# A change to a kernel

A Trainium2 kernel in raw Bass. Each change is traced through the code before it is run; then its result is given, and at the end why.

## The inputs

From the reference program:

~~~python
kernel_name = 'mk_adaln_attn_ffn_d1_seqx_r8_b8c92d'
~~~

The reference program's inputs, by name, type and shape:

~~~text
x: float32 [128, 32, 512]
cond_128: float32 [128, 128]
fside_S_0: float32 [32]
L0_cond_W0: float32 [128, 128]
L0_cond_b0: float32 [128]
L0_cond_W1: float32 [128, 128]
L0_cond_b1: float32 [128]
L0_cond_W2: float32 [128, 8]
L0_cond_b2: float32 [8]
L0_cond_weight: float32 [8, 32, 32, 1]
L0_cond_bias_k: float32 [8, 32]
L0_attn_in_proj_w: float32 [10304, 512]
L0_attn_conv_weight: float32 [6144, 4]
L0_attn_conv_bias: float32 [6144]
L0_attn_dt_bias: float32 [64]
L0_attn_A_log: float32 [64]
L0_attn_D: float32 [64]
L0_attn_norm_weight: float32 [4096]
L0_attn_out_proj_w: float32 [512, 4096]
L0_cond2_weight: float32 [32, 8, 9]
L0_cond2_c_weight: float32 [32, 128]
L0_ffn_qweight: int32 [8, 512, 16]
L0_ffn_lut4: float32 [512, 16]
L0_ffn_lut8: float32 [512, 256]
L0_ffn_bias: float32 [512]
~~~

## The kernel

This version passes the check below. Parts that the changes do not touch are left out, as marked.

~~~python
from contextlib import ExitStack
import concourse.bass as bass
from concourse import mybir
F32 = mybir.dt.float32
F32R = mybir.dt.float32r
I32 = mybir.dt.int32
U8 = mybir.dt.uint8
U16 = mybir.dt.uint16
ALU = mybir.AluOpType
ACT = mybir.ActivationFunctionType
AX = mybir.AxisListType
ds = bass.ds
P = 128
NB, L, DM = 128, 32, 512
TOK = NB * L
BLK = 512
NBLK = TOK // BLK
TT = BLK // P
BT = P // L
KC = DM // P
H, HP, NS, G = 64, 64, 128, 8
INNER = H * HP
GN = G * NS
CONV = INNER + 2 * GN
HG = H // G
GI = INNER // G
CT = GI // P
TAPS = 4
# ... lines 29 to 31 left out
OT = DM // P
NIT = G * NBLK
# ... lines 34 to 36 left out
R = 4
NQ = (KW - 1 + R - 1) // R + 1
MW = P + NQ - 1
CG = 8
# ... lines 41 to 46 left out
NCV = 2 + CT
NPJ_ALL = NCV + CT
NWC = NCV + CT + KC
SEGB = TT * HG * L // 512
# ... lines 51 to 56 left out
RAW_AT = TOP - 4 * (TOK + 2 * TT * DM)
WT_BYTES = 4 * NPJ_ALL * 2 * DM
HT_BYTES = 4 * 2 * KC * BLK
W4_AT = 0
X2P_AT = W4_AT + 4 * OT * DM
X2_AT = X2P_AT + 4 * (BLK // L) * MW
CTX_AT = X2_AT + 4 * TT * DM
# ... lines 64 to 67 left out
class Places:
    def __init__(self, nc, at, end):
        self.nc, self.at, self.end = nc, at, end
    def take(self, name, shape, dt=F32):
        self.at = (self.at + 31) // 32 * 32
        t = self.nc.alloc_sbuf_tensor_at(name, shape, dt, offset=self.at)
# ... lines 74 to 83 left out
def next_place(nc):
    return (nc.sbuf_base + 31) // 32 * 32
def same_line(nc, sb, name, partner):
    gap = (partner - next_place(nc)) % LINE
    if gap:
        sb(name, [P, gap // 4])
# ... lines 90 to 96 stand in the diff
    def sem(name):
        return ctx.enter_context(nc.semaphore(name))
    sb = Places(nc, sh.stage_at, sh.wot_at).take
    cond = sb("cond", [NB, 128])
    cond_t = sb("cond_t", [128, NB])
    cw = sb("cw", [L, 128])
# ... lines 103 to 123 left out
    bits = Places(nc, sh.wot_at, sh.wnext_at).take("bits", [P, 8, OT, DM], U8)
    w4 = Places(nc, sh.wnext_at, sh.wnext_at + 4 * OT * DM).take("w4", [P, OT, DM])
    ht = [Places(nc, sh.gy_at, sh.gy_at + HT_BYTES).take("ht_out", [P, 2, KC, BLK], F32R), sh.ht]
    over_segr = Places(nc, sh.segr_at, sh.segr_at + 4 * 2 * TT * HG * L)
    leaf = [over_segr.take(f"leaf4_{n}", [P, DM]) for n in range(3)]
    sp_e = over_segr.take("sp_e", [P, 2 * TT * H])
    raw = [nc.alloc_sbuf_tensor_at(f"raw{n}", [P, DM], F32, offset=TOP + 4 * DM * (2 * n + 1)) for n in range(NPJ_ALL)]
    turned = Places(nc, sh.wnext_at + 8 * DM, sh.wnext_at + 16 * DM).take("turned", [P, 2, L // 2, L])
    experts = Places(nc, sh.dtx_at, sh.dtx_at + 4 * L * L).take("experts", [NEXP, L * L])
    over_dtx = Places(nc, sh.dtx_at, sh.dtx_at + 4 * TT * GI)
    dt_v = over_dtx.take("dt_v", [H, 2, BLK])
# ... lines 135 to 141 left out
    wdt = Places(nc, sh.segr_at + 12 * DM, sh.segr_at + 16 * DM).take("wdt", [H, DM])
    aggb_row = Places(nc, sh.acc_at, sh.acc_at + 16 * BLK).take("aggb_row", [2, 4 * BLK], F32R)
    p_mlp, p_wdt = sh.bank[4:6]
    p_h = sh.bank[2:4] + sh.bank[0:2]
    p_agg = sh.bank[0:2]
    p_dt = sh.bank[6:8]
# ... lines 148 to 186 left out
    sh.s_mixed = s_lo
    sh.s_turned = s_wps
# ... lines 189 to 194 left out
    def high_of(n):
        if n < NPJ_ALL:
            return sh.wt[:, n, 0, :, :].rearrange("p k c -> p (k c)"), sh.bank[TURN[n]][:, :]
        k = n - NPJ_ALL
        return sh.wot[:, 0, :, k * P:(k + 1) * P], sh.bank[TURN[n]][:, :].rearrange("p (c d) -> p c d", c=CT)
# ... lines 200 to 204 left out
    def copy_block(copy, c, lo, hi):
        rows = slice(c * L, (c + 1) * L)
        return copy(mix[rows, lo:hi, c * L:(c + 1) * L], turned[rows, :, :, lo:hi].rearrange("p u o t -> p t (u o)"))
# ... lines 208 to 210 left out
    def act_copy(act):
        return lambda dst, src: act.activation(dst, src, ACT.Copy)
    def by_position(plane):
        return plane.rearrange("p t (w s k) -> p t w k s", s=8, k=4)
    def sync_part(sp):
# ... lines 216 to 226 left out
        for u in range(2):
            sp.sem_inc(s_hst[u], 16)
# ... lines 229 to 235 left out
        rows = sh.aggb_d.rearrange("h b o -> h (b o)")
        w_v = a["L0_cond2_weight"].rearrange("(q o) i k -> q i o k", o=CG)
        for s in range(R):
            for q in range(L // CG):
                lo = s * L + q * CG
                sp.dma_start(sh.cbn[lo:lo + CG, :, :], w_v[q]).then_inc(sh.s_cbn, 16)
# ... lines 242 to 247 left out
        for j in range(NBLK):
# ... lines 249 to 252 left out
            if j == 1:
                lo = block_at(4)
                sp.dma_start(aggb_row[:, 0:2 * BLK].bitcast(F32), rows[:, lo * BLK:(lo + 2) * BLK]).then_inc(s_row[1], 16)
            if j == 3:
                for place in (6, 7):
                    lo = block_at(place)
                    sp.dma_start(aggb_row[:, (place - 4) * BLK:(place - 3) * BLK].bitcast(F32), rows[:, lo * BLK:(lo + 1) * BLK]).then_inc(s_row[2], 16)
# ... lines 260 to 266 left out
    def gpsimd_part(pool):
        pool.memset(sh.ident[:, :], 0.0).then_inc(s_const, 1)
        pool.wait_ge(s_const, 1)
        pool.affine_select(out=sh.ident[:, :], in_=sh.ident[:, :], compare_op=ALU.not_equal, fill=1.0,
# ... lines 271 to 298 left out
    def tensor_part(pe):
        def turn(n):
# ... lines 301 to 306 left out
            for k in range(KC):
                ins = pe.transpose(sh.bank[TURN[n]][:, k * P:(k + 1) * P], raw_chunk(n)[:, k * P:(k + 1) * P], sh.ident[:, :])
            ins.then_inc(s_wps, 1)
        def warm(times, where=p_wdt):
            for _ in range(times):
                pe.transpose(where[:, 0:P], sh.ident[:, :], sh.ident[:, :])
# ... lines 313 to 315 left out
        pe.transpose(p_mlp[:, 0:NB], cond[:, :], sh.ident[:, :])
        pe.transpose(p_mlp[:, NB:NB + L], cw[:, :], sh.ident[0:L, 0:L]).then_inc(s_pe, 1)
# ... lines 318 to 333 left out
        pe.transpose(p_agg[0][0:NEXP, 0:NB], att[:, :], sh.ident[:, :]).then_inc(s_pe, 1)
# ... lines 335 to 346 left out
        def bias_row(j, k, last=False):
            if not last:
                pe.wait_ge(s_lo, KC * j + k + 1)
            ins = pe.matmul(p_h[k][:, :], ones_row[:, :], aggb_row[:, j % 4 * BLK:(j % 4 + 1) * BLK],
                            start=not last, stop=last, skip_group_check=True)
            if last:
# ... lines 353 to 369 left out
        def turn_dt(jj):
# ... lines 371 to 375 left out
            for u in range(2):
                for t in range(TT):
                    ins = pe.transpose(p_dtT[jj % 2][:, (TT * u + t) * H:(TT * u + t + 1) * H], dt_v[:, u, t * P:(t + 1) * P],
                                       sh.ident[0:H, 0:H])
# ... lines 380 to 388 left out
        for k in range(KC):
            bias_row(0, k, last=True)
        pe.wait_ge(s_wdt, 16)
        for k in range(KC):
            ins = pe.transpose(p_wdt[:, k * H:(k + 1) * H], wdt[:, k * P:(k + 1) * P], sh.ident[0:H, 0:H])
# ... lines 394 to 397 left out
        for jj in range(NBLK // 2):
            j = 2 * jj
            if jj:
# ... lines 401 to 403 left out
                elif jj == 2:
# ... lines 405 to 407 left out
                elif jj == 3:
# ... lines 409 to 447 left out
    def scalar_part(act):
# ... lines 449 to 455 left out
        def weight_high(n):
            act.wait_ge(s_wps, n + 1)
            dst, src = high_of(n)
            act.activation(dst, src, ACT.Copy).then_inc(s_whi, 1)
# ... lines 460 to 466 left out
        act.dma_start(wdt[:, :], a["L0_attn_in_proj_w"][INNER + CONV:INNER + CONV + H, :]).then_inc(s_wdt, 16)
        act.wait_ge(s_dve, 9)
        for h in range(2):
            act.dma_start(aggb_row[h:h + 1, :].bitcast(F32), aggb[block_at(0) * (BLK // L):(block_at(3) + 1) * (BLK // L), h, :].bitcast(F32)).then_inc(s_row[0], 16)
# ... lines 471 to 479 left out
        act.activation(sh.mask_gtr[:, :], sh.mask_gt[:, :], ACT.Copy).then_inc(s_neg, 1)
# ... lines 481 to 488 left out
        def softplus_log(jj):
# ... lines 490 to 494 left out
            act.activation(sp_e[:, :], sp_e[:, :], ACT.Exp, scale=-1.0).then_inc(s_dtexp, 1)
            act.wait_ge(s_dtexp, 2 * jj + 1)
            act.activation(sp_e[:, :], sp_e[:, :], ACT.Ln, bias=1.0).then_inc(s_dtexp, 1)
        def high(j, k):
# ... lines 499 to 501 left out
            act.activation(ht[j % 2][:, 0, k, :], p_h[k][:, :], ACT.Copy).then_inc(s_hi, 1)
        def low_plane(b):
            act.activation(sh.low_bits[:, b, :, :].rearrange("p t (w k s) -> p t w k s", s=8, k=4), by_position(bits[:, b, :, :]),
                           ACT.Copy).then_inc(s_plane, 1)
        for jj in range(NBLK // 2):
# ... lines 507 to 520 left out
            else:
                act.wait_ge(s_pe, 9)
                act.activation(wdt_t[:, 0, :, :].rearrange("p k h -> p (k h)"), p_wdt[:, 0:KC * H], ACT.Copy).then_inc(s_act, 1)
# ... lines 524 to 527 left out
                act.activation(sh.mask0[:, :, :].rearrange("p t (w k s) -> p t w k s", s=8, k=4), by_position(bits[:, 0, :, :]), ACT.Copy,
                               scale=-1.0).then_inc(s_plane, 1)
# ... lines 530 to 534 left out
            elif jj == 1:
# ... lines 536 to 543 left out
            if jj == 2:
                act.wait_ge(s_bits, 4)
                act.activation(sh.hi[:, :, :].rearrange("p t (w k s) -> p t w k s", s=8, k=4), by_position(bits[:, 4, :, :]),
                               ACT.Copy).then_inc(s_plane, 1)
# ... lines 548 to 552 left out
            elif jj == 1:
# ... lines 554 to 561 left out
    def vector_part(dve):
        bit_words = bits[:, :, :, :].rearrange("p n t i -> p (n t i)").bitcast(I32)
        WORDS = OT * DM // 4
# ... lines 565 to 570 left out
        def make_lut_differences(lut):
            pair = lut[:, :, :].rearrange("p t (c u) -> p t c u", u=2).bitcast(I32)
            dve.tensor_tensor(pair[:, :, :, 1], pair[:, :, :, 1], pair[:, :, :, 0], ALU.bitwise_xor).then_inc(s_lutx, 1)
# ... lines 574 to 586 left out
        dve.sem_inc(s_lo, KC)
# ... lines 588 to 658 left out
        def decode(jj):
            def pair(n, dst, done=0):
                if NW4 * jj + done:
                    dve.wait_ge(s_w4, NW4 * jj + done)
                dve.tensor_scalar(dst.bitcast(I32), sh.mask0[:, jj, :], lut4[:, jj, 2 * n + 1:2 * n + 2].bitcast(I32),
                                  lut4[:, jj, 2 * n:2 * n + 1].bitcast(I32), ALU.bitwise_and, ALU.bitwise_xor).then_inc(s_w4, 1)
            def join(b, dst, src, done):
                if jj == 0:
                    dve.wait_ge(s_plane, b + 1)
                dve.wait_ge(s_w4, NW4 * jj + done)
                dve.copy_predicated(dst, sh.low_bits[:, b, jj, :], src).then_inc(s_w4, 1)
# ... lines 670 to 674 left out
            la, (lb, lc, ld) = w4[:, jj, :], [x[:, :] for x in leaf]
            pair(0, la)
            pair(1, lb)
# ... lines 678 to 681 left out
            pair(2, lc)
# ... lines 683 to 686 left out
            join(1, la, lb, 2)
            pair(3, ld)
            next_low(1)
            pair(4, lb, 4)
            join(1, lc, ld, 5)
            pair(5, ld, 7)
            next_low(2)
            join(2, la, lc, 7)
            if jj == 1:
                join_high_bits()
            elif jj == OT - 1:
                next_low(3)
            pair(6, lc, 9)
            join(1, lb, ld, 8)
            if jj < OT - 1:
                next_low(3)
            pair(7, ld, 11)
# ... lines 704 to 706 left out
            join(1, lc, ld, 12)
# ... lines 708 to 710 left out
            join(2, lb, lc, 13)
            if jj < OT - 1:
                next_low(5)
            join(3, la, lb, 14)
# ... lines 715 to 726 left out
def attend_part(nc, a, sh, ctx):
    def sem(name):
        return ctx.enter_context(nc.semaphore(name))
    place = Places(nc, next_place(nc), RAW_AT)
    sb = place.take
    sh.stage_at = place.at
    stage = [sb(f"stage{n}", [P, DM]) for n in range(NSTAGE)]
    wt, ht, acc = sh.wt, sh.ht, sh.acc
    sh.wot_at = place.at
    wot = sb("wot", [P, 2, CT, DM], F32R)
    sh.wnext_at = place.at
    wnext = sb("wnext", [P, 2, 2, DM], F32R)
    cvw = sb("cvw", [P, NCV, TAPS])
    cvb = sb("cvb", [P, NCV])
    dsk = sb("dsk", [P, CT])
    nw = sb("nw", [P, CT])
    xc, z, y = sh.xc, sh.z, sh.y
    adt = sb("adt", [P, TT, HG])
    adts = sb("adts", [P, 2, TT * HG], F32R)
    rv = sb("rv", [P, TT])
    r = sb("r", [P, TT])
    here = sb("here", [P, DM], U8)
    warm = sb("warm", [P, 1])
    ssum = sb("ssum", [P, TT])
    gy_at = sh.gy_at = place.skip_to_line_of(sh.wot_at)
    gy = sb("gy", [P, CT, 2, BLK], F32R)
    sh.segr_at = place.skip_to_line_of(sh.mask_gtr_at)
    segr = sb("segr", [P, 2, TT * HG, L], F32R)
    decay = y[:, CT // 2:, :].rearrange("p c n -> p (c n)").rearrange("p (t h l) -> p t h l", t=TT, h=HG)
# ... lines 756 to 771 stand in the diff
    s_nturn = [sem(f"s2_next_turned{u}") for u in range(2)]
    s_ngo = sem("s2_next_turn_may_start")
    s_nready = sem("s2_next_halves_there")
    s_njoin = sem("s2_next_joined")
    s_nhi = sem("s2_nhi")
    s_nlo = sem("s2_nlo")
    s_nst = sem("s2_nst")
    s_wt = [sem(f"s2_wt{n}") for n in range(NCV + CT)]
    s_wot = sem("s2_wot")
    sh.s_wt, sh.s_wot = s_wt, s_wot
# ... lines 782 to 788 left out
    s_tap = sem("s2_tap")
    s_cvstep = sem("s2_cvstep")
    s_conv = sem("s2_conv")
    s_silu = sem("s2_silu")
    s_z = sem("s2_z")
    s_adt = sem("s2_adt")
# ... lines 795 to 802 stand in the diff
    s_step = sem("s2_dt_spread")
    s_stepped = sem("s2_decay_times_dt")
    s_m = sem("s2_scan_matrix")
    s_yp = sem("s2_yp")
    s_y = sem("s2_y")
    s_u = sem("s2_u")
# ... lines 809 to 818 left out
    s_w8 = sem("s2_w8")
    s_w8go = sem("s2_w8_operands_ready")
    NCP, NDP = 6, 3
    NPJ = NCV + CT
    cw = a["L0_attn_conv_weight"]
    cb = a["L0_attn_conv_bias"].rearrange("(c o) -> c o", o=1)
# ... lines 825 to 831 stand in the diff
        sp.sem_inc(s_accst, 16)
        sp.sem_inc(s_ht, 16)
        load_conv_params(0, sp)
        load_d_norm(0, sp)
    sh.first_params = first_params
    def load_d_norm(g, queue):
        for u in range(2):
            queue.dma_start(dsk[u * HP:(u + 1) * HP, :], d_v[u, ds(g, 1), :].to_broadcast([HP, CT])).then_inc(s_dnp, 16)
        queue.dma_start(nw[:, :], nw_v[ds(g, 1)].rearrange("o p c -> p (o c)")).then_inc(s_dnp, 16)
    def sync_part(sp):
# ... lines 842 to 844 left out
        def load_raw(g, j):
            for u in range(2):
                if j < NBLK - 1:
                    sp.dma_start(stage[u][:, :], weight_rows(a, 2 * j + u, g)).then_inc(s_raw[u], 16)
                else:
                    sp.sem_inc(s_raw[u], 16)
        def store_next(g, j):
            for u in range(2):
# ... lines 853 to 855 left out
                else:
                    sp.sem_inc(s_nst, 16)
        def turn_next(it):
            sp.wait_ge(s_nst, 32 * it + 64)
            sp.sem_inc(s_ngo, 1)
            for u in range(2):
                sp.wait_ge(s_nsplit, 2 * it + u + 1)
# ... lines 863 to 868 stand in the diff
            nxt = g + 1
            turn = j == NBLK - 1 and not last
            def exchange():
                if not last:
                    sp.wait_ge(s_nlo, 2 * it + 2)
                    sp.sem_inc(s_ngo, 1)
                    load_raw(nxt, j)
                    store_next(g, j)
                sp.wait_ge(s_accst, 16 * it + 16)
                if not first:
                    sp.dma_start(acc[:, :, :], acc_v[j]).then_inc(s_accin, 16)
# ... lines 880 to 899 stand in the diff
            if over:
                sp.wait_ge(s_proj, NPJ * it + 7)
                sp.dma_start(sh.w4_nat[:, :, :].rearrange("p t i -> p (t i)"), sh.w4_d).then_inc(sh.s_w, 16)
                x2p_v = sh.acc_d.rearrange("(j b i) (s m) -> j s i b m", b=BLK // L, i=L, s=R)
                for h in range(2):
                    bs = slice(h * BLK // L // 2, (h + 1) * BLK // L // 2)
                    for s in range(R):
                        sp.dma_start(sh.x2p0[s * L:(s + 1) * L, bs, 1:1 + P], x2p_v[0, s, :, bs, :]).then_inc(sh.s_x2p[0][h], 16)
                sp.dma_start(sh.x2_0[:, :, :, :].rearrange("p t r m -> p t (r m)"), acc_v[0]).then_inc(sh.s_x2[0], 16)
            sp.wait_ge(s_proj, NPJ * (it + 1))
            if not over:
                load_h((j + 1) % NBLK)
            if first:
# ... lines 913 to 918 stand in the diff
            if turn:
                n = NPJ - 1
                sp.dma_start(wt[:, n, :, :, :].rearrange("p a k n -> p (a k n)").bitcast(F32),
                             sh.wt_d[ds(g, 1), n].rearrange("o p n -> p (o n)")).then_inc(s_wt[n], 16)
                sp.wait_ge(s_u, CT * (it + 1))
# ... lines 924 to 930 left out
        sp.sem_inc(s_nst, 32)
        sp.wait_ge(sh.s_turned, NWC)
        for j in range(NBLK):
            step(0, j, False, first=True)
        with sp.Fori(1, G - 1) as g:
            for j in range(NBLK):
                step(g, j, False)
        for j in range(NBLK):
            step(G - 1, j, True)
        sp.wait_ge(s_nst, 32 * NBLK * (G - 1) + 32)
    def gpsimd_part(pool):
        def join_next(it):
            for u in range(2):
                pool.wait_ge(s_nturn[u], 16 * it)
                pool.sem_inc(s_nready, 1)
                pool.tensor_copy(stage[u][:, :].bitcast(U16).rearrange("p (n a) -> p a n", a=2),
# ... lines 947 to 952 left out
        def scan_products(g, j):
            it = NBLK * g + j
            for half in range(2):
                pool.wait_ge(s_adt, 4 * it + 3 + half)
                pool.wait_ge(s_seg, SEGB * it + SEGB)
                pool.tensor_tensor(segr[:, half, :, :], adts[:, half, :].bitcast(F32).unsqueeze(2).to_broadcast([P, TT * HG, L]),
                                   sh.mask_le[:, :].unsqueeze(1).to_broadcast([P, TT * HG, L]), ALU.mult).then_inc(s_segr, 1)
            pool.wait_ge(s_m, SEGB * it + SEGB)
            pool.sem_inc(s_stepgo, 1)
            pool.tensor_tensor(step_of[:, :, :, :], sh.dt[:, ds(TT * j, TT), ds(HG * g, HG)].unsqueeze(3).to_broadcast([P, TT, HG, L]),
                               sh.mask_le[:, :].unsqueeze(1).unsqueeze(1).to_broadcast([P, TT, HG, L]), ALU.mult).then_inc(s_step, 1)
        def decay_products(g, j):
            it = NBLK * g + j
            pool.wait_ge(s_step, it + 1)
            for q in range(SEGB):
                tiles = slice(q * TT // SEGB, (q + 1) * TT // SEGB)
                pool.wait_ge(s_exp, SEGB * it + q + 1)
# ... lines 970 to 987 left out
        for s in range(R):
# ... lines 989 to 993 left out
            pool.wait_ge(s_stepped, SEGB * s + 2 * SEGB)
            rows = slice(s * L, (s + 1) * L)
            same = sh.gmask[rows, rows].rearrange("p (g o) -> p g o", o=CG)
            for q in range(NQ):
                for r_out in range(R):
                    k = R * q + s - r_out
                    if 0 <= k < KW:
                        pool.tensor_tensor(sh.cbq[rows, q, r_out, :].rearrange("p (g o) -> p g o", o=CG),
                                           sh.cbn[rows, :, k].unsqueeze(1).to_broadcast([L, L // CG, CG]), same,
# ... lines 1003 to 1006 left out
        def scan_pass(g, j, prepare):
            if prepare:
                join_next(NBLK * g + j)
            scan_products(g, j)
            if prepare:
                low_next(NBLK * g + j)
            decay_products(g, j)
            root(NBLK * g + j)
        with pool.Fori(1 + R, NBLK) as j:
            scan_pass(0, j, True)
        with pool.Fori(1, G - 1) as g:
            with pool.Fori(0, NBLK) as j:
                scan_pass(g, j, True)
        with pool.Fori(0, NBLK - 1) as j:
            scan_pass(G - 1, j, False)
        scan_products(G - 1, NBLK - 1)
        decay_products(G - 1, NBLK - 1)
        pool.wait_ge(s_proj, NPJ * (NIT - 1) + 7)
        pool.memset(sh.x2p0[:, :, 0:1], 0.0).then_inc(sh.s_halo, 1)
        pool.memset(sh.x2p0[:, :, 1 + P:], 0.0).then_inc(sh.s_halo, 1)
        root(NIT - 1)
    def tensor_part(pe):
        def attend(g, j):
            it = NBLK * g + j
            products = [(l, rr, k) for l, rr in PASSES for k in range(KC)]
            def part_of_project(n, lo, hi):
                pb = bank[PROJ_BANK[n]]
                for q, (l, rr, k) in list(enumerate(products))[lo:hi]:
                    ins = pe.matmul(pb[:, :], wt[:, n, l, k, :], ht[:, rr, k, :], start=(q == 0), stop=(q == len(products) - 1))
                return ins
# ... lines 1037 to 1046 stand in the diff
                        h = 2 * c + u
# ... lines 1048 to 1054 stand in the diff
                pe.wait_ge(s_acc, TT * it + TT)
                for q in range(SEGB):
                    for half in range(2):
                        ins = pe.matmul(bank[SEG[q]][:, :], sh.mask_gtr[:, :],
                                        segr[:, half, q * 2 * HG:(q + 1) * 2 * HG, :].rearrange("p h l -> p (h l)"),
                                        start=(half == 0), stop=(half == 1))
                    ins.then_inc(s_seg, 1)
            pe.wait_ge(s_ht, 16 * it + 16)
            for n in range(NCV):
                if n == 0:
                    pe.wait_ge(s_y, CT * it + CT)
                elif n >= 3:
                    pe.wait_ge(s_conv, NCV * it + n - 2)
                project(n)
                if n == NCV - 3:
                    sum_segments()
            for c in range(CT - 2):
# ... lines 1072 to 1095 stand in the diff
                ins = scan(c)
            ins.then_inc(s_yp, 1)
            part_of_project(third, len(products) // 2, len(products)).then_inc(s_proj, 1)
            project(NCV + CT - 1)
            for c in range(CT):
                if c == CT - 1:
                    pe.wait_ge(s_y, CT * it + 2 * CT)
                    pe.wait_ge(s_sqsum, (CT - 1) * (it + 1))
                    for t in range(TT):
                        ins = pe.transpose(bank[SSQ][:, t * P:(t + 1) * P], y[:, 0, t * P:(t + 1) * P], sh.ident[:, :])
                    ins.then_inc(s_sqturn, 1)
                pe.wait_ge(s_ulo, CT * it + c + 1)
                for t in range(TT):
                    if c == 0 and OUT[t] in PROJ_BANK[NCV + CT - 2:]:
                        pe.wait_ge(s_z, CT * it + CT + 3 + PROJ_BANK[NCV + CT - 2:].index(OUT[t]))
                    for q, (l, rr) in enumerate(PASSES):
                        ins = pe.matmul(bank[OUT[t]][:, :], gy[:, c, l, t * P:(t + 1) * P], wot[:, rr, c, :],
# ... lines 1113 to 1115 left out
        with pe.Fori(0, G) as g:
# ... lines 1117 to 1122 left out
        for t in range(2):
            conv2(pe, bank[t], sh.x2p0, sh.cbq, t).then_inc(sh.s_cv, 1)
    def scalar_part(act):
        def attend(g, j, prepare, opening=False):
            it = NBLK * g + j
            def silu(n):
                act.wait_ge(s_conv, NCV * it + n + 1)
                act.activation(xc[:, n, :], xc[:, n, :], ACT.Silu).then_inc(s_silu, 1)
            def gate(c):
# ... lines 1132 to 1138 stand in the diff
            def square(c):
                act.activation(y[:, c, :], y[:, c, :], ACT.Square).then_inc(s_sq, 1)
            def tap(n):
                act.wait_ge(s_proj, NPJ * it + n + 1)
                if n == 0:
                    act.wait_ge(s_cvp, 16 * NCP * g + 16 * NCP)
                act.activation(xc[:, n, :], bank[PROJ_BANK[n]][:, :], ACT.Identity, bias=cvb[:, n:n + 1],
                               scale=cvw[:, n, TAPS - 1:TAPS]).then_inc(s_tap, 1)
            def next_high(u):
                act.wait_ge(s_njoin, 2 * it + u + 1)
                act.wait_ge(s_nst, 32 * it + 32)
                act.activation(wnext[:, u, 0, :], stage[u][:, :], ACT.Copy).then_inc(s_nhi, 1)
            def next_split(u):
                act.wait_ge(s_raw[u], 16 * it + 16)
# ... lines 1153 to 1182 stand in the diff
            skip(2)
            skip(3)
            gate(2)
            high(0)
            square(0)
# ... lines 1188 to 1199 stand in the diff
                ins = act.activation(bank[SSQ][:, t * P:(t + 1) * P], bank[SSQ][:, t * P:(t + 1) * P], ACT.Copy, accum_out=ssum[:, t:t + 1])
            ins.then_inc(s_ssq, 1)
        attend(0, 0, True, opening=True)
        with act.Fori(1, NBLK) as j:
            attend(0, j, True)
        with act.Fori(1, G - 1) as g:
            with act.Fori(0, NBLK) as j:
                attend(g, j, True)
        with act.Fori(0, NBLK) as j:
            attend(G - 1, j, False)
    def vector_part(dve):
        lut8 = sh.lut8[:, :, :].rearrange("p t c -> p (t c)").bitcast(I32)
        la, lb, lc, ld = (x[:, :] for x in leaf)
        def attend(wt_tile, gl, j, prepare, first=False):
            g = G // OT * wt_tile + gl
# ... lines 1215 to 1217 left out
            def pair(n, dst, done):
                w8_step(done)
                dve.tensor_scalar(dst.bitcast(I32), sh.mask0[:, wt_tile, :], lut8[:, ds(NLOW * it + 2 * n + 1, 1)],
                                  lut8[:, ds(NLOW * it + 2 * n, 1)], ALU.bitwise_and, ALU.bitwise_xor).then_inc(s_w8, 1)
            def join(b, dst, src, done=None):
                if done is not None:
# ... lines 1224 to 1229 stand in the diff
                                  ALU.is_equal).then_inc(s_w8, 1)
            dve.wait_ge(s_segr, 2 * it + 2)
            dve.tensor_tensor(adt[:, :, :], sh.dt[:, ds(TT * j, TT), ds(HG * g, HG)],
                              sh.neg_a[:, ds(HG * g, HG)].unsqueeze(1).to_broadcast([P, TT, HG]), ALU.mult).then_inc(s_adt, 1)
            dve.wait_ge(s_adt, 4 * it + 1)
            dve.tensor_scalar(adt[:, :, :], adt[:, :, :], DECAY_FLOOR, None, ALU.max).then_inc(s_adt, 1)
# ... lines 1236 to 1240 left out
            for n in range(NCV):
                dve.wait_ge(s_tap, NCV * it + n + 1)
                for k in range(1, TAPS):
                    src = bank[PROJ_BANK[n]][:, :].rearrange("p (b l) -> p b l", l=L)[:, :, 0:L - k]
                    dst = xc[:, n, :].rearrange("p (b l) -> p b l", l=L)[:, :, k:L]
                    ins = dve.scalar_tensor_tensor(dst, src, cvw[:, n, TAPS - 1 - k:TAPS - k], dst, ALU.mult, ALU.add)
                    if k < TAPS - 1:
# ... lines 1248 to 1258 stand in the diff
                    dve.wait_ge(s_cb, it + 1)
                dve.wait_ge(s_stepped, SEGB * it + q + 1)
                products = bank[CB][:, 0:TT * L].rearrange("p (t l) -> p t l", t=TT)
                dve.tensor_tensor(m[:, tiles, :, :], products[:, tiles, :].unsqueeze(2).to_broadcast([P, TT // SEGB, HG, L]),
# ... lines 1263 to 1274 stand in the diff
            def by_residue(plane):
                return plane.rearrange("p (t b l) -> p b t l", t=TT, l=L)
# ... lines 1277 to 1283 stand in the diff
                dve.wait_ge(s_z, CT * it + CT + c + 1)
                dve.wait_ge(s_y, CT * it + CT + c + 1)
                dve.scalar_tensor_tensor(z[:, c, :], z[:, c, :], nw[:, c:c + 1], y[:, c, :], ALU.mult, ALU.mult).then_inc(s_u, 1)
            def add_squares(c):
                dve.wait_ge(s_sq, CT * it + c + 1)
                if c > 1:
# ... lines 1290 to 1298 left out
            low(1)
            gated(2)
            add_squares(1)
            add_skip(3)
            low(2)
            gated(3)
# ... lines 1305 to 1310 stand in the diff
            join(2, lb, lc, 14)
            dve.wait_ge(s_ssq, it + 1)
            dve.tensor_scalar(rv[:, :], ssum[:, :], 1.0 / GI, EPS, ALU.mult, ALU.add).then_inc(s_rv, 1)
            join(3, la, lb, 15)
            w8_step(16)
            dve.sem_inc(s_w8go, 1)
            dve.copy_predicated(sh.w8[:, wt_tile, :], here[:, :], la).then_inc(s_w8, 1)
            dve.wait_ge(s_r, it + 1)
            if first:
# ... lines 1320 to 1322 left out
            for t in range(TT):
                dve.wait_ge(s_out, TT * it + t + 1)
                if first:
# ... lines 1326 to 1328 left out
                before = z[:, t, :].rearrange("p (m r) -> p r m", r=R) if first else by_remainder(acc[:, t, :])
                dve.scalar_tensor_tensor(by_remainder(acc[:, t, :]), by_remainder(bank[OUT[t]][:, :]), r[:, t:t + 1], before,
                                         ALU.mult, ALU.add).then_inc(s_acc, 1)
        with dve.Fori(0, NBLK) as j:
            attend(0, 0, j, True, first=True)
        with dve.Fori(0, NBLK) as j:
            attend(0, 1, j, True)
        for wt_tile in range(1, OT):
            with dve.Fori(0, G // OT - (wt_tile == OT - 1)) as gl:
                with dve.Fori(0, NBLK) as j:
                    attend(wt_tile, gl, j, True)
        with dve.Fori(0, NBLK) as j:
            attend(OT - 1, G // OT - 1, j, False)
    def open_gpsimd(pool):
        pool.sem_inc(s_segr, 2)
        pool.sem_inc(s_njoin, 2)
        pool.sem_inc(s_nlo, 2)
    def open_tensor(pe):
        pe.sem_inc(s_seg, SEGB)
    def open_scalar(act):
        act.sem_inc(s_z, CT)
        act.sem_inc(s_nhi, 2)
    def open_vector(dve):
        dve.sem_inc(s_y, CT)
        dve.sem_inc(s_acc, TT)
        dve.sem_inc(s_rv, 1)
        dve.sem_inc(s_m, SEGB)
        dve.sem_inc(s_w8, 1)
    return ((open_gpsimd, open_tensor, open_scalar, open_vector),
            (sync_part, gpsimd_part, tensor_part, scalar_part, vector_part))
def mix_and_attend(nc, a, sh):
    with ExitStack() as ctx:
        sh.bank = [sh.low_banks[:, n, :] for n in range(BT)] + [ctx.enter_context(nc.psum_tensor(f"bank{n}", [P, 512], F32)) for n in range(BT, 8)]
# ... lines 1362 to 1396 left out
def stage3(nc, a, sh, out):
    with ExitStack() as ctx:
        def sb(name, shape, dt=F32):
            return ctx.enter_context(nc.sbuf_tensor(name, shape, dt))
        def sem(name):
            return ctx.enter_context(nc.semaphore(name))
        w4, ctxb, bias, cbq = sh.w4_nat, sh.ctx_all, sh.bias, sh.cbq
        wq_at = next_place(nc)
        wq = sb("wq", [P, 2, 2, R, DM], F32R)
        x2 = [sh.x2_0, sb("x2_1", [P, TT, R, P])]
        x2p = [sh.x2p0, sb("x2p1", [P, BLK // L, MW])]
        xb = sb("x2b", [P, TT, DM])
# ... lines 1409 to 1415 left out
        res = [sb(f"res{u}", [P, TT, DM]) for u in range(2)]
# ... lines 1417 to 1446 left out
        with nc.Block() as block:
            x2_v = sh.acc_d.rearrange("(j t p) d -> j p t d", t=TT, p=P)
            x2p_v = sh.acc_d.rearrange("(j b i) (s m) -> j s i b m", b=BLK // L, i=L, s=R)
            out_v = out.rearrange("b i d -> (b i) d").rearrange("(j t p) d -> j t p d", t=TT, p=P)
            @block.sync
            def _(sp):
# ... lines 1453 to 1455 left out
                def load_phases(jj, u, halves=(0, 1)):
                    for h in halves:
                        bs = slice(h * BLK // L // 2, (h + 1) * BLK // L // 2)
# ... lines 1459 to 1464 left out
                for u in range(2):
                    sp.sem_inc(s_out[u], 16 * TT)
# ... lines 1467 to 1509 left out
            def _(pe):
                pe.sem_inc(s_y, TT)
                n = 0
                pe.wait_ge(s_w, 16)
                for w in (w4, sh.w8):
                    for r in range(R):
                        if READ_OUT[n]:
                            pe.wait_ge(s_wlo, READ_OUT[n])
                        for t in range(OT):
                            ins = pe.transpose(p_tr[n][:, t * P:(t + 1) * P], w[:, t, :].rearrange("p (m r) -> p r m", r=R)[:, r, :],
                                               sh.ident[:, :])
# ... lines 1521 to 1553 left out
            def _(act):
                def weights_high(q):
                    for r in range(R):
                        act.wait_ge(s_wps, R * q + r + 1)
                        act.activation(wq[:, q, 0, r, :], p_tr[R * q + r][:, :], ACT.Copy).then_inc(s_whi, 1)
                def tile(j, t):
                    act.wait_ge(s_x3, TT * j + t + 3)
                    act.wait_ge(s_y, TT * j + t + 1)
                    act.activation(x3t[:, 0, t, :, :], x3[t % 2][:, :, :], ACT.Copy).then_inc(s_x3hi, 1)
# ... lines 1563 to 1574 left out
            def _(dve):
                dve.sem_inc(s_x3, 2)
                dve.sem_inc(s_x3lo, 2)
                dve.sem_inc(s_sqs, 2)
                dve.sem_inc(s_hot, 4)
                dve.sem_inc(s_fin, TT)
# ... lines 1581 to 1631 left out
def build(nc, a, out):
    sh = Shared()
    with ExitStack() as ctx:
        def sb(name, shape, dt=F32):
            return ctx.enter_context(nc.sbuf_tensor(name, shape, dt))
        ctx.enter_context(nc.allow_non_contiguous_dma(reason="parameters laid out by channel, a few KB"))
        sh.ident = sb("ident", [P, P])
        sh.ones = sb("ones", [P, P])
        sh.w8 = sb("w8", [P, OT, DM])
        sh.cbn = sb("cbn", [P, CG, KW])
        sh.cbq = sb("cbq", [P, NQ, R, L])
        sh.gmask = sb("gmask", [P, P])
        def sem(name):
            return ctx.enter_context(nc.semaphore(name))
        sh.s_accst = sem("residual_stored")
        sh.s_cbn = sem("conv2_weights_loaded")
        sh.s_mask = sem("conv2_mask")
        sh.s_cbq = sem("conv2_weights_spread")
        sh.s_halo = sem("halo_zeroed")
        sh.s_w = sem("w4_loaded")
        sh.s_par = sem("ctx_bias_loaded")
        sh.s_x2 = [sem(f"rows_loaded{u}") for u in range(2)]
        sh.s_x2p = [[sem(f"phases_loaded{u}{h}") for h in range(2)] for u in range(2)]
        sh.s_cv = sem("conv2_done")
        sh.low_banks = ctx.enter_context(nc.psum_tensor("low_banks", [P, BT, 512], F32))
        sh.p_cv = [sh.low_banks[:, u, :] for u in range(2)]
        def at_top(name, shape, offset, dt=F32):
            return nc.alloc_sbuf_tensor_at(name, shape, dt, offset=TOP + offset)
        sh.mix = nc.alloc_sbuf_tensor_at("mix", [P, NBLK * TT, P], F32, offset=RAW_AT)
        sh.xb = [nc.alloc_sbuf_tensor_at(f"xb{u}", [P, TT, DM], F32, offset=RAW_AT + 4 * TOK + 4 * TT * DM * u) for u in range(2)]
        sh.xc = nc.alloc_sbuf_tensor_at("xc", [P, NCV, BLK], F32, offset=RAW_AT)
        sh.z = nc.alloc_sbuf_tensor_at("z", [P, CT, BLK], F32, offset=RAW_AT + 4 * NCV * BLK)
        sh.y = nc.alloc_sbuf_tensor_at("y", [P, CT, BLK], F32, offset=RAW_AT + 4 * (NCV + CT) * BLK)
        sh.leaf8 = [nc.alloc_sbuf_tensor_at(f"leaf8_{n}", [P, DM], F32, offset=RAW_AT + 4 * (NCV + 2 * CT) * BLK + 4 * DM * n) for n in range(2)]
        sh.wt = at_top("wt", [P, NCV + CT, 2, KC, P], 0, F32R)
        sh.ht = at_top("ht", [P, 2, KC, BLK], WT_BYTES, F32R)
        sh.acc = at_top("acc", [P, TT, DM], WT_BYTES + HT_BYTES)
        sh.w4_nat = at_top("w4_nat", [P, OT, DM], W4_AT)
        sh.x2p0 = at_top("x2p0", [P, BLK // L, MW], X2P_AT)
        sh.x2_0 = at_top("x2_0", [P, TT, R, P], X2_AT)
        sh.ctx_all = at_top("ctx_all", [P, TOK], CTX_AT)
        sh.bias = at_top("bias", [P, DM], BIAS_AT)
        attn = ctx.enter_context(ExitStack())
        def sb2(name, shape, dt=F32):
            return attn.enter_context(nc.sbuf_tensor(name, shape, dt))
        sh.mask_cb = sb2("mask_cb", [P, P])
        sh.mask_gt = sb2("mask_gt", [P, P])
        sh.mask_gtr_at = next_place(nc)
        sh.mask_gtr = sb2("mask_gtr", [P, P], F32R)
        sh.mask_le = sb2("mask_le", [P, L])
        sh.neg_half = sb2("neg_half", [P, TT])
        sh.code_no = sb2("code_no", [P, NLOW])
        sh.dt = sb2("dt_all", [P, TOK // P, H])
        sh.neg_a = sb2("neg_a", [P, H])
        sh.mask0 = sb2("mask0", [P, OT, DM], I32)
        sh.low_bits = sb2("low_bits", [P, 4, OT, DM], U8)
        sh.hi = sb2("hi_code", [P, OT, DM], U8)
        sh.lut8 = sb2("lut8", [P, OT, NCODE])
        sh.h_d = nc.dram_tensor("h_d", (NBLK, P, 2 * KC * BLK), F32).ap()
        sh.acc_d = nc.dram_tensor("acc_d", (TOK, DM), F32).ap()
        sh.aggb_d = nc.dram_tensor("aggb_d", (2, NB, L), F32).ap()
        sh.ctxb_d = nc.dram_tensor("ctxb_d", (NB, L), F32).ap()
        sh.wt_d = nc.dram_tensor("wt_d", (G, NWC, P, 2 * KC * P), F32).ap()
        sh.w4_d = nc.dram_tensor("w4_d", (P, OT * DM), F32).ap()
# ... lines 1696 to 1702 left out
def kernel(**inputs):
# ... lines 1704 to 1712 left out
    out = nc.dram_tensor("out_0", (NB, L, DM), F32, kind="ExternalOutput").ap()
# ... lines 1714 to 1716 left out
~~~

## The check

Each version is built for the chip and then run in the instruction-level simulator with its race detector on. The run must end, and the outputs must be finite and agree with the reference within bounds. A version can fail by a data race, a semaphore race, a deadlock, NaN or inf, wrong values, a read of memory that it has not written, or a refusal by the build. The simulator fills memory that was never written with NaN and refuses most reads of bytes that still belong to an earlier tile.

## Change 1, to the kernel above

~~~diff
--- before.py
+++ after.py
@@ -90,7 +90,7 @@
 def weight_rows(a, n, g):
     if n >= NPJ_ALL:
         return a["L0_attn_out_proj_w"].rearrange("(m r) i -> r m i", r=R)[n - NPJ_ALL, :, ds(g * GI, GI)]
-    first = ([2 * INNER + g * NS, 2 * INNER + GN + g * NS] + [INNER + g * GI + c * P for c in range(CT)]
+    first = ([INNER + g * GI + c * P for c in range(CT)] + [2 * INNER + g * NS, 2 * INNER + GN + g * NS]
              + [g * GI + c * P for c in range(CT)])
     return a["L0_attn_in_proj_w"][ds(first[n], P), :]
 def mix_part(nc, a, sh, ctx):
@@ -756,16 +756,19 @@
     sh.cbm_at = place.at
     sb("qw_room", [P, TT, P])
     sh.dtx_at = place.at
-    dtx = sb("dtx", [P, TT, GI])
+    xturn = sb("xturn", [P, CT, TT, P])
+    xhalf = nc.alloc_sbuf_tensor_at("xhalf", [P, CT, 2, BLK], U16, offset=gy_at + 8 * TT * HG * L)
+    thalf = [nc.alloc_sbuf_tensor_at(f"thalf{c}", [P, 2 * TT, P], U16,
+                                     offset=(gy_at, sh.segr_at + 8 * BLK)[c // 2] + 4 * BLK * (c % 2)) for c in range(CT)]
     m = nc.alloc_sbuf_tensor_at("m", [P, TT, HG, L], F32, offset=gy_at)
-    halves = [nc.alloc_sbuf_tensor_at(f"halves{u}", [P, 2, DM], U16, offset=gy_at + 8 * TT * HG * L + 4 * DM * u) for u in range(2)]
+    halves = [nc.alloc_sbuf_tensor_at(f"halves{u}", [P, 2, DM], U16, offset=sh.segr_at + 4 * DM * u) for u in range(2)]
     turned = [nc.alloc_sbuf_tensor_at(f"turned_halves{u}", [P, 2 * KC, P], U16, offset=sh.wnext_at + 8 * DM * u + 4 * DM) for u in range(2)]
     step_of = nc.alloc_sbuf_tensor_at("step_of", [P, TT, HG, L], F32, offset=gy_at + 4 * TT * HG * L)
     leaf = stage[2:] + sh.leaf8
     sh.stage, sh.wot = stage, wot
     sh.acc_at = TOP + WT_BYTES + HT_BYTES
     bank = sh.bank
-    XT, SEG, CB, OUT, SSQ = (4, 5, 6, 7), (4, 5), 3, (4, 5, 6, 7), 3
+    SEG, CB, OUT, SSQ = (4, 5), 3, (4, 5, 6, 7), 3
     scanned = sh.low_banks
     s_raw = [sem(f"s2_raw{u}") for u in range(2)]
     s_nsplit = sem("s2_next_split")
@@ -795,8 +798,10 @@
     s_segr = sem("s2_segr")
     s_seg = sem("s2_seg")
     s_exp = sem("s2_exp")
-    s_xt = sem("s2_xt")
-    s_dtx = sem("s2_dtx")
+    s_xsplit = sem("s2_x_split")
+    s_xgo = sem("s2_x_turn_may_start")
+    s_xdma = [sem(f"s2_x_turned{c}") for c in range(CT)]
+    s_xjoin = sem("s2_x_joined")
     s_skip = sem("s2_x_times_d")
     s_cb = sem("s2_cb")
     s_stepgo = sem("s2_step_place_free")
@@ -825,7 +830,7 @@
     d_v = a["L0_attn_D"].rearrange("(g c u) -> u g c", g=G, u=2)
     nw_v = a["L0_attn_norm_weight"].rearrange("(g c p) -> g p c", g=G, p=P)
     def load_conv_params(g, queue):
-        for lo, n, c0 in ((0, 1, INNER + g * NS), (1, 1, INNER + GN + g * NS), (2, CT, g * GI)):
+        for lo, n, c0 in ((CT, 1, INNER + g * NS), (CT + 1, 1, INNER + GN + g * NS), (0, CT, g * GI)):
             queue.dma_start(cvw[:, lo:lo + n, :], cw[ds(c0, n * P), :].rearrange("(c p) k -> p c k", p=P)).then_inc(s_cvp, 16)
             queue.dma_start(cvb[:, lo:lo + n], cb[ds(c0, n * P), :].rearrange("(c p) o -> p (c o)", p=P)).then_inc(s_cvp, 16)
     def first_params(sp):
@@ -863,6 +868,14 @@
                 sp.sem_inc(s_ngo, 1)
                 sp.dma_start_transpose(turned[u][:, :, :], halves[u][:, :, :].rearrange("p a n -> p (a n)")).then_inc(s_nturn[u], 16)
         x_v = a["x"].rearrange("b i d -> (b i) d").rearrange("(j t p) d -> j p t d", t=TT, p=P)
+        TURNS_AT = (2, 3, 4, 6)
+        def turn_x(it, c):
+            if c == 2:
+                sp.wait_ge(s_seg, SEGB * it + 2 * SEGB)
+                sp.sem_inc(s_xgo, 1)
+            sp.wait_ge(s_xsplit, CT * it + c + 1)
+            sp.sem_inc(s_xgo, 1)
+            sp.dma_start_transpose(thalf[c][:, :, :], xhalf[:, c, :, :].rearrange("p a n -> p (a n)")).then_inc(s_xdma[c], 16)
         def step(g, j, last, first=False):
             it = NBLK * g + j
             over = last and j == NBLK - 1
@@ -880,20 +893,20 @@
                 else:
                     sp.sem_inc(s_ngo, 1)
             if not turn:
+                for c in range(CT):
+                    turn_x(it, c)
                 exchange()
-                if not last:
-                    turn_next(it)
             if turn:
                 sp.wait_ge(s_nst, 32 * it + 32)
                 sp.sem_inc(s_ngo, 1)
                 for n in range(NPJ - 1):
+                    if n in TURNS_AT:
+                        turn_x(it, TURNS_AT.index(n))
                     sp.wait_ge(s_proj, NPJ * it + n + 1)
                     sp.dma_start(wt[:, n, :, :, :].rearrange("p a k n -> p (a k n)").bitcast(F32),
                                  sh.wt_d[ds(g, 1), n].rearrange("o p n -> p (o n)")).then_inc(s_wt[n], 16)
-                    if n == NCV - 3:
+                    if n == TURNS_AT[-1]:
                         exchange()
-                    elif n == NCV - 1:
-                        turn_next(it)
                     if n == NCV:
                         sp.wait_ge(s_conv, NCV * (it + 1))
                         load_conv_params(nxt, sp)
@@ -913,6 +926,8 @@
                 for t in range(TT):
                     sp.wait_ge(s_ulo, CT * it + t + 1)
                     sp.dma_start(z[:, t, :], x_v[j, :, t, :]).then_inc(s_xin[t], 16)
+            if not last:
+                turn_next(it)
             if over:
                 sp.dma_start(sh.ctx_all[:, :], sh.ctxb_d.rearrange("b o -> (b o)").partition_broadcast(P)).then_inc(sh.s_par, 16)
                 sp.dma_start(sh.bias[:, :], a["L0_ffn_bias"].partition_broadcast(P)).then_inc(sh.s_par, 16)
@@ -1037,10 +1052,6 @@
             def project(n):
                 pe.wait_ge(s_wt[n], 16 * g + 16)
                 part_of_project(n, 0, len(products)).then_inc(s_proj, 1)
-            def turn_x(t):
-                for c in range(CT):
-                    ins = pe.transpose(bank[XT[t]][:, c * P:(c + 1) * P], xc[:, 2 + c, t * P:(t + 1) * P], sh.ident[:, :])
-                ins.then_inc(s_xt, 1)
             def scan(c):
                 for t in range(TT):
                     for u in range(2):
@@ -1048,7 +1059,7 @@
                         for b in range(BT):
                             rows = slice(b * L, (b + 1) * L)
                             ins = pe.matmul(scanned[u * HP:(u + 1) * HP, b, (c * TT + t) * L:(c * TT + t + 1) * L],
-                                            dtx[rows, t, h * HP:(h + 1) * HP], m[rows, t, h, :], start=True, stop=True)
+                                            xturn[rows, c, t, u * HP:(u + 1) * HP], m[rows, t, h, :], start=True, stop=True)
                 return ins
             def sum_segments():
                 pe.wait_ge(s_segr, 2 * it + 4)
@@ -1072,24 +1083,20 @@
                 pe.wait_ge(s_conv, NCV * it + 4 + c)
                 project(NCV + c)
             pe.wait_ge(s_wot, 16 * KC * g + 16 * KC)
-            pe.wait_ge(s_silu, NCV * it + 2)
+            pe.wait_ge(s_silu, NCV * it + NCV)
             pe.wait_ge(s_rv, it + 1)
             for t in range(TT):
                 for b in range(BT):
                     cols = slice(t * P + b * L, t * P + (b + 1) * L)
-                    ins = pe.matmul(bank[CB][b * L:(b + 1) * L, t * L:(t + 1) * L], xc[:, 0, cols], xc[:, 1, cols],
+                    ins = pe.matmul(bank[CB][b * L:(b + 1) * L, t * L:(t + 1) * L], xc[:, CT, cols], xc[:, CT + 1, cols],
                                     start=True, stop=True)
             ins.then_inc(s_cb, 1)
-            pe.wait_ge(s_silu, NCV * it + NCV)
             pe.wait_ge(s_exp, SEGB * it + SEGB)
-            for t in range(TT):
-                turn_x(t)
-            pe.wait_ge(s_dtx, TT * it + 1)
             third = NCV + CT - 2
             pe.wait_ge(s_wt[third], 16 * g + 16)
             part_of_project(third, 0, len(products) // 2)
             pe.wait_ge(s_m, SEGB * it + 2 * SEGB)
-            pe.wait_ge(s_dtx, TT * it + TT)
+            pe.wait_ge(s_xjoin, CT * it + CT)
             pe.wait_ge(s_z, CT * it + CT + 2)
             pe.wait_ge(s_conv, NCV * it + NCV)
             for c in range(CT):
@@ -1132,7 +1139,7 @@
                 act.wait_ge(s_proj, NPJ * it + NCV + c + 1)
                 act.activation(z[:, c, :], bank[PROJ_BANK[NCV + c]][:, :], ACT.Silu).then_inc(s_z, 1)
             def skip(c):
-                act.activation(xc[:, 2 + c, :], xc[:, 2 + c, :], ACT.Copy, scale=dsk[:, c:c + 1]).then_inc(s_skip, 1)
+                act.activation(xc[:, c, :], xc[:, c, :], ACT.Copy, scale=dsk[:, c:c + 1]).then_inc(s_skip, 1)
             def high(c):
                 act.wait_ge(s_u, CT * it + c + 1)
                 act.activation(gy[:, c, 0, :], z[:, c, :], ACT.Copy).then_inc(s_uhi, 1)
@@ -1153,30 +1160,36 @@
                 act.activation(halves[u][:, :, :], stage[u][:, :].bitcast(U16).rearrange("p (n a) -> p a n", a=2),
                                ACT.Copy).then_inc(s_nsplit, 1)
             act.activation(warm[:, :], sh.ones[:, 0:1], ACT.Silu)
+            def split(c):
+                act.wait_ge(s_silu, NCV * it + c + 1)
+                act.activation(xhalf[:, c, :, :], xc[:, c, :].bitcast(U16).rearrange("p (n a) -> p a n", a=2),
+                               ACT.Copy).then_inc(s_xsplit, 1)
+            def join_x(c):
+                act.wait_ge(s_xdma[c], 16 * it + 16)
+                act.activation(xturn[:, c, :, :].rearrange("p t n -> p (t n)").bitcast(U16).rearrange("p (n a) -> p a n", a=2),
+                               thalf[c][:, :, :].rearrange("p (a t) n -> p a (t n)", a=2), ACT.Copy).then_inc(s_xjoin, 1)
             tap(0)
             if prepare and not opening:
                 next_high(0)
                 next_high(1)
-            for n in range(1, NCV - 2):
+            for n in range(1, CT):
                 tap(n)
                 silu(n - 1)
+                split(n - 1)
             for q in range(SEGB):
                 act.wait_ge(s_seg, SEGB * it + SEGB + q + 1)
                 act.activation(decay[:, 2 * q:2 * q + 2, :, :].rearrange("p t h l -> p (t h l)"),
                                bank[SEG[q]][:, :], ACT.Exp).then_inc(s_exp, 1)
-            tap(NCV - 2)
-            silu(NCV - 3)
-            tap(NCV - 1)
-            if prepare:
-                next_split(0)
-                next_split(1)
-            silu(NCV - 2)
-            silu(NCV - 1)
+            tap(CT)
+            silu(CT - 1)
+            tap(CT + 1)
+            split(CT - 1)
+            silu(CT)
+            silu(CT + 1)
             gate(0)
             gate(1)
-            for t in range(TT):
-                act.wait_ge(s_xt, TT * it + t + 1)
-                act.activation(dtx[:, t, :], bank[XT[t]][:, :], ACT.Copy).then_inc(s_dtx, 1)
+            join_x(CT - 1)
+            act.wait_ge(s_xsplit, CT * it + CT)
             act.wait_ge(s_dnp, 16 * NDP * g + 16 * NDP)
             skip(0)
             skip(1)
@@ -1188,12 +1201,13 @@
             gate(3)
             high(1)
             square(1)
-            for u in range(2 if prepare else 0):
-                act.wait_ge(s_nturn[u], 16 * it + 16)
             high(2)
             square(2)
             high(3)
             square(3)
+            if prepare:
+                next_split(0)
+                next_split(1)
             act.wait_ge(s_sqturn, it + 1)
             act.wait_ge(s_rv, it + 1)
             for t in range(TT):
@@ -1224,6 +1238,10 @@
                     w8_step(done)
                     dve.sem_inc(s_w8go, 1)
                 dve.copy_predicated(dst, sh.low_bits[:, b, wt_tile, :], src).then_inc(s_w8, 1)
+            def join_x(c):
+                dve.wait_ge(s_xdma[c], 16 * it + 16)
+                dve.tensor_copy(xturn[:, c, :, :].rearrange("p t n -> p (t n)").bitcast(U16).rearrange("p (n a) -> p a n", a=2),
+                                thalf[c][:, :, :].rearrange("p (a t) n -> p a (t n)", a=2)).then_inc(s_xjoin, 1)
             def find_here(done):
                 w8_step(done)
                 dve.tensor_scalar(here[:, :], sh.hi[:, wt_tile, :], sh.code_no[:, ds(NBLK * gl + j, 1)], None,
@@ -1248,11 +1266,14 @@
                         ins.then_inc(s_cvstep, 1)
                         dve.wait_ge(s_cvstep, (TAPS - 2) * (NCV * it + n) + k)
                 ins.then_inc(s_conv, 1)
+                if n == CT - 1:
+                    join_x(0)
+                    join_x(1)
+                elif n == CT:
+                    join_x(2)
             pair(0, la, 0)
             pair(1, lb, 0)
             pair(2, lc, 0)
-            pair(3, ld, 0)
-            find_here(0)
             def scan_matrix(q):
                 tiles = slice(q * TT // SEGB, (q + 1) * TT // SEGB)
                 if q == 0:
@@ -1263,12 +1284,11 @@
                                   decay[:, tiles, :, :], ALU.mult).then_inc(s_m, 1)
             for q in range(SEGB):
                 scan_matrix(q)
+            pair(3, ld, 0)
+            find_here(0)
             join(1, la, lb, 5)
             join(1, lc, ld)
             pair(4, lb, 6)
-            pair(5, ld, 7)
-            join(2, la, lc)
-            join(1, lb, ld, 9)
             def low(c):
                 dve.wait_ge(s_uhi, CT * it + c + 1)
                 dve.tensor_tensor(gy[:, c, 1, :], z[:, c, :], gy[:, c, 0, :].bitcast(F32), ALU.subtract).then_inc(s_ulo, 1)
@@ -1277,7 +1297,7 @@
             def add_skip(c):
                 dve.wait_ge(s_yp, it + 1)
                 dve.wait_ge(s_skip, CT * it + c + 1)
-                dve.tensor_tensor(by_residue(y[:, c, :]), by_residue(xc[:, 2 + c, :]),
+                dve.tensor_tensor(by_residue(y[:, c, :]), by_residue(xc[:, c, :]),
                                   scanned[:, :, c * P:(c + 1) * P].rearrange("p b (t l) -> p b t l", l=L),
                                   ALU.add).then_inc(s_y, 1)
             def gated(c):
@@ -1305,6 +1325,9 @@
             add_squares(2)
             low(3)
             add_squares(3)
+            pair(5, ld, 7)
+            join(2, la, lc)
+            join(1, lb, ld, 9)
             pair(6, lc, 10)
             pair(7, ld, 11)
             join(1, lc, ld, 13)
~~~

### Trace

1. Hunks in order.
 - `weight_rows`: the in_proj rows become x (4 chunks), B, C, z.
 - Buffers: `dtx` becomes `xturn`; `xhalf` is added at gy+8192; `thalf[0..1]` lie at gy+0 and gy+2048, `thalf[2..3]` at segr+4096 and segr+6144; `halves` moves from gy+8192 to segr+0 and segr+2048. `XT` goes.
 - Semaphores: `s_xt` and `s_dtx` go; `s_xsplit`, `s_xgo`, `s_xdma[4]` and `s_xjoin` come.
 - `load_conv_params`: x at 0..3, B at 4, C at 5.
 - sync: `turn_x` added; `turn_next` moved to near the end of `step`.
 - PE: x transposes removed; scan reads `xturn`; CB reads `xc[CT]`, `xc[CT+1]`; the `s_silu` wait is moved and widened.
 - ACT: `split`, `join_x(3)`; `next_split` moved after `square(3)`; the `s_nturn` waits removed.
 - DVE: `join_x(0..2)`; some w8 pairs and joins moved; `add_skip` reads `xc[c]`.

2. Indices. CT=4, NCV=6, NPJ=10, TT=4, SEGB=2. Weight row, conv parameter and `xc` slot must agree. Rows 0..3 are INNER+g*GI+c*P, which is conv channel g*GI+c*P, loaded at lo=0. B at INNER+g*NS in conv terms is row 2*INNER+g*NS, slot 4. C is slot 5. CB uses 4 and 5; `skip` and `add_skip` use c. Consistent.

3. Layout of the turn. `xhalf[:, c]` is [P, 2, 512] U16, so column a*512+t*128+q. Transposed into [P, 8, 128], block a*4+t holds channels of tile t, half a. The join reads `"p (a t) n -> p a (t n)"` and writes U16 element (n a), putting the halves back together. U16 values survive an fp32 copy exactly. The scan's lhsT `xturn[rows, c, t, u*HP...]` is [32, 64], head 2c+u. dt is still in m through `step_of`. The values hold.

4. Deadlock question, ordinary step. sync first does `turn_x(0)`: needs split(0), after tap(1), so project(1). `turn_x(2)` needs `s_seg` 2*it+4, from `sum_segments` after project(3), which needs only conv count 2. DVE sits at join_x(0), join_x(1) after conv index 3; ACT's split(0), split(1) come before that, so it moves. join_x(2) comes after conv 4, hence after tap(4) and the exps, so after `s_seg`. ACT's join_x(3) follows split(3). No cycle.

5. Deadlock, turn step (j=7). n=2: `turn_x(0)` needs projections through 1; n=3 through 2; n=4 through 3; n=6: split(3) is after tap(5), needing project(5), whose weights of this group are still loaded. At n=7 sync waits on project(7), which does not need DMA 3. `turn_next` now waits `s_nsplit` after `square(3)`; project(9) of this group needs no later sync action. It runs through.

6. gy overlaps. m is gy 0..4096, the same bytes as `thalf[0..1]`. DVE reads those in join_x(0), join_x(1), and writes m later, behind its own `s_cvstep` waits in the convs that follow the joins. The DMA that writes thalf follows split(c), which follows taps of this iteration and so PE's earlier gy reads (matmuls complete in program order). xhalf (8192..16384) against `high(2)`, `high(3)`: DVE waited `s_xdma[0..2]` before `s_u`, and ACT itself waited `s_xdma[3]`. Ordered. Whether the mix part's last stores from `ht_out` precede the first split stands in lines left out.

7. segr overlaps, second half. `thalf[2..3]` are written after `if c == 2: sp.wait_ge(s_seg, SEGB * it + 2 * SEGB)`, so the sums have read segr. Pool rewrites half 1 after `s_adt` of it+1, which DVE gives after join_x(2) and after `s_skip` incremented behind ACT's join_x(3). Ordered.

8. segr overlaps, first half: `halves[u]` fill segr 0..4096. ACT's `next_split` writes them after the exps of this iteration, so after the sums. Then `sp.dma_start_transpose(turned[u]..., halves[u]...)` reads them, signalling `s_nturn[u]`. Does pool's next write of `segr[:, 0]` follow that read? In a middle pass, say it=20: pool runs `join_next(20)`, with `pool.wait_ge(s_nturn[u], 16 * it)`=320, which is the transposes of it=0..19 landed; only then `scan_products`. Closed there by that wait.

9. Last trip with a prepare: it=55 (g=6, j=7). ACT's `attend(6, 7, True)` does `next_split`; `load_raw` at j=7 only increments `s_raw`, but the split and `turn_next(55)` still run, since `last` is False. So two transposes read segr 0..4096 and raise `s_nturn[u]` to 896. Who waits for 896? `join_next(55)` waited 880. Pool at it=56 is `scan_pass(G - 1, j, False)`, where `if prepare:` skips `join_next`. The old line that waited for `16 * it + 16` was ACT's `act.wait_ge(s_nturn[u], 16 * it + 16)`, deleted in this change.

10. Is there another path from those transposes to pool's write at it=56? `scan_products(7, 0)` waits `s_adt` 4*56+3 and `s_seg` 2*56+2.
 - `s_seg` 114 is the sums of it=55, before the split.
 - `s_adt` comes from DVE at the start of it=56, after its waits of it=55 on `s_ssq`, `s_r` and `s_out`. Those reach ACT's `next_split`, so the write to `halves` is ordered.
 - They do not reach the transposes: sync only issues these after `s_nsplit`, and issues `load_h` before them.
 - The DMAs sync issues afterwards (among them the last `wt` tile and acc) do not help either: nothing that pool waits for before this write follows a wait on one of them.
 - `s_xdma` of it=56 comes later than the pool write.

 So the read of `halves` by the it=55 transposes and the pool write of `segr[:, 0]` at it=56 have no order between them. In time they may be some microseconds apart, but nothing enforces it.

11. Could left-out lines close it? Those of `step` near 924-930 follow the new `turn_next`. A wait there on `s_nturn` would order sync only, and pool needs a chain from sync; the `wt` load of slot 9 feeds a projection after `sum_segments`, too late for pool's segr. Nothing printed supplies one.

12. Remaining places. Removing the PE wait on `s_dtx` before the third projection: bank 4 or 5 was last read by the exps, and `pe.wait_ge(s_exp, SEGB * it + SEGB)` stays. `s_xjoin` gets three DVE and one ACT increment per trip, and is waited only at the full 4*it+4; no partial meeting. All transposes come from SP, one stream, so the crossbar corruption of two streams does not arise. The w8 pair order and counts are unchanged, only later. `xturn` keeps the 8192 bytes of `dtx`.

13. Weighing. Values, operands and waits hold through all trips where pool joins. The one fault is at the change from it=55 to it=56: the deleted ACT wait was the only consumer of the last transposes' completion, and `halves` now shares bytes with `segr[:, 0]`. A detector of unordered accesses would be expected to report a data race between the transposing DMA's read and pool's product write.

Verdict before the run: it fails with a data race (chance of passing: 14 in 100).

### Result

The version failed with a data race.

~~~text
RaceCondition: Single-core race (core 0)
WRITE(segr_83) without proper synchronization with prior op READ(halves0_92) that updates s2_next_turned0 to 896, but this WRITE only waited on s2_next_turned0 >= 880. The prior op is SDMA packets on HWDGE queue of SP (qSPDynamicHW) engines 0,1,2,3,4,5,6,7,8,9,10,11,12,13,14,15 (#939 on engine 0).
Prior Instruction I-1340 :  SP DmaTransposeAnt out=[dt.uint16@turned_halves0_94_set:[[1024, 128], [128, 8], [1, 128]]] in=[dt.uint16@halves0_92_set:[[1024, 128], [1, 1024]]] tile_src_rows=16 tile_src_cols=128  update:S[s2_next_turned0]+=16
Current Instruction I-1905 :  PL TensorTensor wait:S[s2_seg]>=R[Pool_tmp_1902] out=[dt.float32r@segr_83_set:[[2048, 128], [1, 1024]]] in=[dt.float32@adts_76_set:[[64, 128], [1, 32], [0, 32]], dt.float32@mask_le_set:[[32, 128], [0, 32], [1, 32]]] op=AluOpType.mult  update:S[s2_segr]++1
~~~

## Trying a fix

Steps 9 and 10 found this: the unordered READ(halves0_92) raises s2_next_turned0 to 896, while Pool's WRITE(segr_83) has waited only for 880. Pool must await 896 on both semaphores; one wait before its last group's loop covers every later write and keeps change 1's placement.

~~~diff
--- before.py
+++ after.py
@@ -1033,4 +1033,6 @@
             with pool.Fori(0, NBLK) as j:
                 scan_pass(g, j, True)
+        for u in range(2):
+            pool.wait_ge(s_nturn[u], 16 * NBLK * (G - 1))
         with pool.Fori(0, NBLK - 1) as j:
             scan_pass(G - 1, j, False)
~~~

16 * 8 * 7 is 896, the full count of each semaphore, so both reads of halves precede Pool's write at it=56. No later increment exists to meet the wait. The transposes need only it=55 work, whose Pool part is already issued, so no cycle is visible. The space and other counts stay the same. The remaining risk is a second fault in the last group, which the first one hid, or in left-out lines. Chance of passing: 86 in 100.

The patched version passed the check.

The run confirms that the reported race is gone and that no second fault hid behind it in the simulator; the patched version was not run on a chip. The patch cures the fault, with one wait per `u`, two in all, not "one wait". It gives up overlap between the last transposes and Pool's first product of group 7. "Pool must await 896" is too strong: ACT could wait after `next_split`, reaching Pool through `s_ssq` and `s_adt`.

## Why change 1 failed

The rule: a compute engine may take a DMA's read of a buffer as over once it has a path from the full count of the DMA's completion semaphore; here Pool's write of those bytes had no such path, nor any other order after the read. Before the change, `halves` lay in `gy`, and ACT's `act.wait_ge(s_nturn[u], 16 * it + 16)` stood before `high(2)`. The change moved the buffer and deleted that wait.

On a chip the two accesses would be unordered too: the DMA page says that only the completion semaphore orders. The harm is likely none. The transposes only read `segr`'s bytes, at j=7 `load_raw` loads no new piece, and the one printed consumer of the result, `join_next(56)`, is skipped. Not run.

The trace in hindsight. The forecast was right. Steps 8 to 10 decided it.

Step 4 is false where it says project(3) "needs only conv count 2": `s_conv, NCV * it + n - 2` at n=3 is 6*it+1, and the sums after it also wait on `s_segr` and `s_acc`. Its result, no deadlock, still stands.

Step 5 is false where it says that at n=6 the weights of project(5) "are still loaded": at n=5 the loop has waited for project(5) and issued the new load of `wt[:, 5]`. Its result stands, because project(5) is then done. Step 10 says that `s_xdma` of it=56 comes later than the pool write; that is enforced only for chunks 2 and 3, through the `s_seg` wait in `turn_x`. Its conclusion stands, since nothing that pool waits for before the write follows `s_xdma` of it=56.

Step 12 on banks 4 and 5 rests on `PROJ_BANK`, which is left out. Step 6 left the first split against `ht_out` open, and step 11 left unseen lines open. The patched version, which adds only the two waits, settles step 6 for the simulator; the reported race itself settles step 11, since no left-out line closed it.

To carry over. When a buffer moves onto another engine's bytes and that engine's guard is a wait on the previous trip's count, check the first trip that skips the guard: before the bytes are written again, the writing engine needs a path from the last count raised, or some other order after the read.
